# A change to a kernel

A Trainium2 kernel in raw Bass. Each change is traced through the code before it is run; then its result is given, and at the end why.

## The inputs

From the reference program:

~~~python
kernel_name = 'mk_adj_ffn_d2_adj_r2_7bce83'
~~~

The reference program's inputs, by name, type and shape:

~~~text
x: float32 [128, 64, 256]
adj: float32 [128, 64, 64]
nodemask: float32 [128, 64]
L0_gnn_Wqk: float32 [256, 512]
L0_gnn_Wv: float32 [256, 256]
L0_ffn_wg: float32 [256, 8]
L0_ffn_bg: float32 [8]
L0_ffn_w1: float32 [8, 256, 512]
L0_ffn_w3: float32 [8, 256, 512]
L0_ffn_w2: float32 [8, 512, 256]
L1_gnn_W1: float32 [256, 256]
L1_gnn_b1: float32 [256]
L1_gnn_W2: float32 [256, 256]
L1_gnn_b2: float32 [256]
L1_gnn_W3: float32 [256, 256]
L1_gnn_b3: float32 [256]
L1_ffn_Wg: float32 [256, 16]
L1_ffn_bg: float32 [16]
L1_ffn_We: float32 [16, 256, 256]
L1_ffn_be: float32 [16, 256]
~~~

## The kernel

This version passes the check below. Parts that the changes do not touch are left out, as marked.

~~~python
from contextlib import ExitStack
import concourse.bass as bass
from concourse import mybir
from concourse.bass import IndirectOffsetOnAxis, ds
F32 = mybir.dt.float32
F32R = mybir.dt.float32r
I32 = mybir.dt.int32
U32 = mybir.dt.uint32
ALU = mybir.AluOpType
ACT = mybir.ActivationFunctionType
AX = mybir.AxisListType
P = 128
GRAPHS, NODES, D = 128, 64, 256
TOKENS = GRAPHS * NODES
TILES = TOKENS // P
GT = 4
GROUPS = TILES // GT
KD = D // P
E0, F0 = 8, 512
# ... lines 20 to 28 left out
ITEMS = sum(PART_ITEMS)
WEIGHTS = 2 * KD * F0 + KF * D
LOADS = 2 * E0
SPARE = E0
EPS = 1e-5
JITTER2 = 2.0 * 0.01
ATT_SCALE = 1.0 / float(D) ** 0.5
CONST = {}
_at = 0
for _name, _n in (("ident", P), ("before", P), ("ones", P), ("half_of", P), ("own_tile", GT),
                  ("rev0", E0), ("rev1", E1), ("restart0", E0 * PART_T[0]),
                  ("restart1", E0 * PART_T[1]), ("tile_start", max(PART_ITEMS)), ("row", 1),
                  ("spare0", SPARE), ("spare1", SPARE), ("last0", E0), ("last1", E0), ("eps", GT), ("minus_half", GT)):
    CONST[_name] = (_n, _at)
    _at += _n
CONST_COLS = _at
def wait(eng, sem, value):
    if isinstance(value, int) and value <= 0:
        return
    eng.wait_ge(sem, value)
class At:
    def __init__(self, h, parity, shift=0):
        self.n = 2 * h + parity + shift
        self.slot = (parity + shift) % 2
        self.used = h + (parity + shift) // 2
def straight(first, last, body):
    for k in range(first, last):
        body(k // 2, k % 2)
def looped(eng, first, last, body):
    with eng.Fori(first // 2, last // 2, 1) as h:
        body(h, 0)
        body(h, 1)
def program(nc, x, adjT, maskT, wqkT, wv, wg0, bg0, w1, w3, w2, gw, gb, wg1, bg1, we, be, const, out):
    ctx = ExitStack()
    with ctx:
        def sb(name, shape, dt=F32):
            return ctx.enter_context(nc.sbuf_tensor(name, shape, dt))
        def sem(name):
            return ctx.enter_context(nc.semaphore(name))
# ... lines 68 to 71 left out
        xs_dram = [dram(f"xs_dram{part}", (PART_ITEMS[part] + SPARE) * P) for part in range(2)]
# ... lines 73 to 91 left out
        def const_of(name, rows=P):
            n, at = CONST[name]
            return cst[0:rows, at:at + n]
        ident = const_of("ident")
# ... lines 96 to 104 left out
        xin = c(2 * GT * D, "p (s j n) -> p s j n", s=2, j=GT)
        xn = c(2 * GT * D, "p (s j n) -> p s j n", s=2, j=GT)
        tt = c(GT * 2 * D, "p (j a k n) -> p j a k n", j=GT, a=2, k=KD)
        v_sb = c(2 * GT * D, "p (s j n) -> p s j n", s=2, j=GT)
        x1 = c(2 * GT * D, "p (s j n) -> p s j n", s=2, j=GT)
        n1 = c(2 * GT * D, "p (s j n) -> p s j n", s=2, j=GT)
# ... lines 111 to 116 left out
        x2 = c(2 * GT * D, "p (s j n) -> p s j n", s=2, j=GT)
        n2 = c(2 * GT * D, "p (s j n) -> p s j n", s=2, j=GT)
# ... lines 119 to 121 left out
        x3 = c(2 * GT * D, "p (s j n) -> p s j n", s=2, j=GT)
# ... lines 123 to 129 left out
        c = Carve(under_f_end)
        g_sb = c(2 * F0, "p (s n) -> p s n", s=2)
        h_sb = c(2 * F0, "p (s n) -> p s n", s=2)
# ... lines 133 to 138 stand in the diff
        rstd1 = sb("rstd1", [P, GT])
        st2 = sb("st2", [P, GT, 6])
        mv2 = sb("mv2", [P, GT, 2])
        ve2 = sb("ve2", [P, GT])
        rstd2 = sb("rstd2", [P, GT])
# ... lines 144 to 177 left out
        hrelu, n3 = xg[:, 0], xg[:, 1]
# ... lines 179 to 201 left out
        rows_zeroed = sem("rows_zeroed")
        xin_in = [sem(f"xin_in{s}") for s in range(2)]
        adj_in = [sem(f"adj_in{s}") for s in range(2)]
# ... lines 205 to 210 stand in the diff
        xn_done = sem("xn_done")
        st2_done = sem("st2_done")
        mv2_done = sem("mv2_done")
        ve2_done = sem("ve2_done")
        rstd2_done = sem("rstd2_done")
        n1_done = sem("n1_done")
        adj_masked = sem("adj_masked")
        tt_mm = sem("tt_mm")
# ... lines 219 to 221 left out
        w_dot = sem("w_dot")
# ... lines 223 to 233 left out
        n1T_mm = sem("n1T_mm")
# ... lines 235 to 271 left out
        mv3_done = sem("mv3_done")
        ve3_done = sem("ve3_done")
        rstd3_done = sem("rstd3_done")
        n2_done = sem("n2_done")
        a_mm = [sem(f"a_mm{i}") for i in range(3)]
# ... lines 277 to 282 left out
        mv4_done = sem("mv4_done")
        ve4_done = sem("ve4_done")
        rstd4_done = sem("rstd4_done")
        n3_done = sem("n3_done")
        n3T_mm = sem("n3T_mm")
# ... lines 288 to 313 left out
        def _(sp):
            def load(dst, src, done):
                sp.dma_start(dst, src).then_inc(done, 16)
# ... lines 317 to 331 left out
            def load_x(g):
                wait(sp, x_copied, g.n - 1)
                sp.sem_inc(sp_held, 1)
                wait(sp, xn_done, GT * (g.n - 1))
                sp.dma_start(xin[:, g.slot], tokens4(x, g.n)).then_inc(xin_in[g.slot], 16)
            def store_x1(g):
                sp.wait_ge(x1_done, g.n + 1)
                sp.dma_start(tokens4(x1_dram, g.n), x1[:, g.slot]).then_inc(x1_out[g.slot], 16)
            def store_n1(g):
                sp.wait_ge(n1_done, g.n + 1)
                sp.dma_start(tokens4(n1_dram, g.n), n1[:, g.slot]).then_inc(n1_out[g.slot], 16)
            def stage_a(nxt2, nxt, prev):
                def body(h, par):
                    g1, g0 = At(h, par, 1), At(h, par, -1)
                    if nxt:
                        load_adj(g1, adj_in, tt_mm, GT * (g1.n - 1))
                    if nxt2:
                        load_x(At(h, par, 2))
                    if prev:
# ... lines 351 to 353 left out
            load_adj(At(0, 0), adj_in, tt_mm, 0)
            load_x(At(0, 1))
            for dst, src in (
# ... lines 357 to 361 left out
            ):
                load(dst, src, consts_in)
# ... lines 364 to 368 left out
            looped(sp, 2, GROUPS - 2, stage_a(True, True, True))
# ... lines 370 to 388 left out
            for s in range(2):
                sp.wait_ge(x1_out[s], 16 * GROUPS // 2)
                sp.wait_ge(n1_out[s], 16 * GROUPS // 2)
            sp.wait_ge(n1T_mm, 2 * GROUPS)
            def load_c(g):
                wait(sp, x3_done, g.n - 1)
                sp.dma_start(x2[:, g.slot], tokens4(x1_dram, g.n)).then_inc(x2_in[g.slot], 16)
            def load_adj_c(g):
                load_adj(g, adjc_in, a_mm[2], 2 * (g.n - 1))
# ... lines 398 to 400 left out
            looped(sp, 6, FI - 1, stage_f(0, 0))
# ... lines 402 to 415 left out
            looped(sp, FI + 5, FI + 5 + E1, stage_f_we)
            looped(sp, FI + 5 + E1, ITEMS, stage_f(1, 1))
# ... lines 418 to 421 left out
            def stage_c(nxt2, nxt, prev):
                def body(h, par):
                    if nxt:
                        load_adj_c(At(h, par, 1))
                    if nxt2:
                        load_c(At(h, par, 2))
                    if prev:
                        store_out(At(h, par, -1))
                return body
            straight(0, 1, stage_c(True, False, False))
            straight(1, 4, stage_c(True, True, True))
            looped(sp, 4, GROUPS - 2, stage_c(True, True, True))
            straight(GROUPS - 2, GROUPS - 1, stage_c(False, True, True))
            straight(GROUPS - 1, GROUPS + 1, stage_c(False, False, True))
            sp.wait_ge(out_out, 16 * GROUPS)
            for s in range(2):
                sp.wait_ge(n1_out[s], 16 * GROUPS // 2)
                sp.wait_ge(ys_out[s], 16 * ITEMS // 2)
        @blk.gpsimd
        def _(pool):
# ... lines 442 to 452 stand in the diff
                pool.sem_inc(pool_held, 1)
                pool.dma_start(xg[:, q.slot], tokens4(n1_dram, q.n)).then_inc(xg_in[q.slot], 16)
# ... lines 455 to 458 left out
            def scatter(q, turn, part):
                if turn == 0:
                    copy_slots(q)
                    pool.wait_ge(slots_copied, q.n + 1)
                    pool.wait_ge(xg_in[q.slot], 16 * (q.used + 1))
                    pool.sem_inc(pool_held, 1)
# ... lines 465 to 469 left out
            def matrix(w, e):
                src = (w1, w3, w2)[w]
                return src[ds(e, 1), :, :].rearrange("e (k p) n -> p (e k) n", p=P)
# ... lines 473 to 483 left out
            def split(q, slot, w):
                pool.wait_ge(raw_in[w], 16 * (q + 1))
                pool.wait_ge(hi_in[w], 16 * (q + 1))
                pool.sem_inc(pool_held, 1)
                pool.tensor_tensor(in_ring(w_lo, w, slot), w_raw[w], in_ring(w_hi, w, slot).bitcast(F32),
                                   ALU.subtract).then_inc(lo_done, 1)
                if w == 2:
                    pool.wait_ge(lo_done, 3 * (q + 1))
                    pool.sem_inc(w_ready, 1)
            def prepare(q, e, slot, more=True):
                used = pool.value_load(used_at[0:1, ds(q - 2, 1)], min_val=1, max_val=ITEMS + 1)
                pool.wait_ge(y_mm, used)
                pool.sem_inc(pool_held, 1)
# ... lines 497 to 506 left out
            def stage_a(nxt, prev, scat):
                def body(h, par):
                    if scat:
                        q = At(h - SCATTER_FROM // 2, par)
# ... lines 511 to 521 stand in the diff
            straight(-1, 0, stage_a(True, False, 0))
            straight(0, 1, stage_a(True, False, 0))
            for e in range(2):
# ... lines 525 to 531 left out
            looped(pool, 8, SCATTER_FROM, stage_a(True, True, 0))
# ... lines 533 to 559 left out
            def gather_y(g, part):
                wait(pool, x2_done, g.n - 1)
                pool.wait_ge(slots_copied, GROUPS + g.n)
                pool.sem_inc(pool_held, 1)
                copy_slots(g)
                pool.wait_ge(slots_copied, GROUPS + g.n + 1)
                pool.sem_inc(pool_held, 1)
# ... lines 567 to 571 left out
            def gather_be(g):
                pool.wait_ge(expert_ready, g.n + 1)
                wait(pool, out_done, g.n)
                pool.sem_inc(pool_held, 1)
                for j in range(GT):
                    pool.indirect_dma_start(beg[:, j], None, be,
# ... lines 578 to 584 stand in the diff
                        gather_y(At(h, par, 2), part)
                    if prev:
                        gather_be(At(h, par, -1))
# ... lines 588 to 594 stand in the diff
            for s in range(2):
                pool.wait_ge(scattered[s], 2 * GT * 16 * GROUPS // 2)
            for par in range(2):
# ... lines 598 to 606 left out
            straight(0, 1, stage_c(True, True, True, False))
            straight(1, 4, stage_c(True, True, True, True))
            straight(4, FG - 2, stage_c(True, True, True, True))
            for s in range(2):
                pool.wait_ge(ys_out[s], 16 * ITEMS // 2)
            looped(pool, FG - 2, GROUPS - 2, stage_c(True, True, True, True, 1))
            straight(GROUPS - 2, GROUPS - 1, stage_c(False, True, True, True))
            straight(GROUPS - 1, GROUPS, stage_c(False, False, True, True))
            straight(GROUPS, GROUPS + 1, stage_c(False, False, False, True))
        @blk.scalar
        def _(act):
# ... lines 618 to 621 left out
            def mask_adj(g):
                act.wait_ge(adj_in[g.slot], 32 * (g.used + 1))
                act.sem_inc(act_held, 1)
                for j in range(GT):
                    a = adj_sb[:, g.slot, j]
                    act.activation(a, a, ACT.Copy, scale=mask[:, ds(g.n * GT + j, 1)]).then_inc(adj_masked, 1)
            def copy_tt(g, j):
                t = g.n * GT + j
                act.wait_ge(tt_mm, t + 1)
# ... lines 631 to 633 left out
            def copy_v(g, j):
                act.wait_ge(uv_mm, g.n * GT + j + 1)
                if j == 0:
                    wait(act, x1_done, g.n - 1)
                act.activation(v_sb[:, g.slot, j], bank[4 + j % 2][:, 0:D], ACT.Copy).then_inc(v_ready, 1)
            def copy_x(g):
                act.wait_ge(xin_in[g.slot], 16 * (g.used + 1))
                wait(act, n1_done, g.n - 1)
                wait(act, x1_out[g.slot], 16 * g.used)
# ... lines 643 to 648 stand in the diff
            def copy_n1T(g, pair):
                act.wait_ge(n1T_mm, 2 * g.n + pair + 1)
                wait(act, logit_mm, g.n)
                act.activation(n1T[:, 2 * pair:2 * pair + 2].rearrange("p j k n -> p (j k n)"),
                               bank[1][:, :], ACT.Copy).then_inc(n1T_ready, 1)
            def copy_logit(g):
                act.wait_ge(logit_mm, g.n + 1)
                act.sem_inc(act_held, 1)
# ... lines 657 to 662 left out
            def stage_a(nxt, cur, prev, last, route=None):
                def body(h, par):
                    g1, g, gp, gl = (At(h, par, d) for d in (1, 0, -1, -2))
                    if cur:
                        copy_tt(g, 1)
                        copy_v(g, 0)
                    if last:
                        copy_n1T(gl, 0)
                    if prev:
                        exp_w(gp)
                    if cur:
                        copy_tt(g, 2)
                        copy_v(g, 1)
                    if last:
# ... lines 677 to 687 stand in the diff
                        copy_v(g, 3)
                    if nxt:
# ... lines 690 to 697 stand in the diff
            straight(2, 4, stage_a(True, True, True, True))
            looped(act, 4, ROUTE_STEPS[0], stage_a(True, True, True, True))
            for k in range(3):
# ... lines 701 to 708 left out
            for s in range(2):
                act.wait_ge(x1_out[s], 16 * GROUPS // 2)
                act.wait_ge(n1_out[s], 16 * GROUPS // 2)
# ... lines 712 to 732 left out
            straight(0, 1, stage_f(True, False, False))
            straight(1, 2, stage_f(True, True, False))
            straight(2, 4, stage_f(True, True, True))
# ... lines 736 to 741 stand in the diff
                act.wait_ge(a_mm[layer], 2 * g.n + pair + 1)
                act.activation(hT[:, 2 * pair:2 * pair + 2].rearrange("p j k n -> p (j k n)"),
                               bank[pair][:, :], ACT.Copy).then_inc(a_ready[layer], 1)
# ... lines 745 to 748 left out
            def copy_n3T(g, pair):
                act.wait_ge(n3T_mm, 2 * g.n + pair + 1)
                wait(act, out_mm, 2 * (g.n - 1) + pair + 1)
                wait(act, m_done, g.n)
                for b in range(2):
                    ins = act.activation(
                        n3z[:, 2 * pair:2 * pair + 2, :, b, b * NODES:(b + 1) * NODES],
                        bank[4 + pair].rearrange("p (j k n) -> p j k n", j=2, k=KD)
                        [:, :, :, b * NODES:(b + 1) * NODES], ACT.Copy)
                ins.then_inc(n3z_ready, 1)
# ... lines 759 to 765 stand in the diff
                        copy_a(g, 0, 0)
                        copy_a(g, 0, 1)
                        relu(g, 0, 0)
                    if prev:
                        copy_n3T(gp, 0)
                    if cur:
                        relu(g, 0, 1)
                    if prev:
                        copy_n3T(gp, 1)
                    if cur:
                        copy_a(g, 1, 0)
                        copy_a(g, 1, 1)
                        relu(g, 1, 0)
                        relu(g, 1, 1)
                    if prev:
                        exp_lg(gp)
# ... lines 782 to 793 stand in the diff
            pe.wait_ge(early_in, 16 * EARLY)
            for b in range(KD):
                for k in range(KD):
# ... lines 797 to 800 left out
            def adj_and_transposes(g, j):
                t = g.n * GT + j
                pe.wait_ge(adj_masked, t + 1)
                pe.wait_ge(xn_done, t + 1)
                wait(pe, tt_ready, t)
                for k in range(KD):
                    pe.matmul(bank[0][:, k * P:(k + 1) * P], xn[:, g.slot, j, k * P:(k + 1) * P],
                              adj_sb[:, g.slot, j], start=True, stop=True)
                for k in range(KD):
                    mm = pe.transpose(bank[0][:, D + k * P:D + (k + 1) * P],
                                      xn[:, g.slot, j, k * P:(k + 1) * P], ident)
                mm.then_inc(tt_mm, 1)
            def u_and_v(g, j):
                t = g.n * GT + j
                pe.wait_ge(tt_ready, t + 1)
                wait(pe, w_dot, t - 1)
# ... lines 817 to 831 left out
            def n1_transposes(g, pair):
                pe.wait_ge(n1_done, g.n + 1)
                wait(pe, n1T_ready, 2 * g.n + pair)
                for j in range(2):
                    for k in range(KD):
                        mm = pe.transpose(bank[1][:, (j * KD + k) * P:(j * KD + k + 1) * P],
                                          n1[:, g.slot, 2 * pair + j, k * P:(k + 1) * P], ident)
                mm.then_inc(n1T_mm, 1)
# ... lines 840 to 847 left out
            def route_counts(part):
# ... lines 849 to 852 left out
                pe.matmul(bank[7][:, 0:n], const_of("ones"), a, start=True, stop=True).then_inc(counts_mm, 1)
            def route_ranks(part):
# ... lines 855 to 857 left out
                pe.matmul(bank[7][:, 0:n], const_of("before"), a, start=True, stop=True).then_inc(ranks_mm, 1)
            def stage_a(nxt, cur, prev, last, route=False):
                def body(h, par):
                    g1, g, gp, gl = (At(h, par, d) for d in (1, 0, -1, -2))
                    if cur:
                        adj_and_transposes(g, 1)
                        u_and_v(g, 0)
                    if prev:
                        w_to_rows(gp)
                    if last:
                        n1_transposes(gl, 0)
                    if cur:
# ... lines 870 to 873 left out
                    if prev:
                        p_to_columns(gp)
                    if last:
                        n1_transposes(gl, 1)
                    if cur:
# ... lines 879 to 883 left out
                    if nxt:
                        adj_and_transposes(g1, 0)
# ... lines 886 to 905 left out
            pe.sem_inc(y_mm, 1)
            def rows_transposes(i):
                pe.wait_ge(xs_in[i.slot], 16 * (i.used + 1))
# ... lines 909 to 959 left out
            looped(pe, 4, ITEMS, stage_f(True, True, True))
            straight(ITEMS, ITEMS + 1, stage_f(False, True, True))
            straight(ITEMS + 1, ITEMS + 2, stage_f(False, False, True))
            def times_adj(g, layer):
                for pair in range(2):
                    if layer == 0:
                        pe.wait_ge(n2_done, g.n + 1)
                        pe.wait_ge(adjc_in[g.slot], 32 * (g.used + 1))
                        src = n2[:, g.slot]
                        wait(pe, a_ready[2], 2 * (g.n - 1) + pair + 1)
                    else:
                        pe.wait_ge(relu_done[layer - 1], 2 * g.n + pair + 1)
                        src = hrelu
                        pe.wait_ge(a_ready[layer - 1], 2 * g.n + pair + 1)
                    for j in range(2):
                        for k in range(KD):
                            mm = pe.matmul(bank[pair][:, (j * KD + k) * P:(j * KD + k + 1) * P],
                                           src[:, 2 * pair + j, k * P:(k + 1) * P],
                                           adj_sb[:, g.slot, 2 * pair + j], start=True, stop=True)
                    mm.then_inc(a_mm[layer], 1)
# ... lines 980 to 991 left out
            def n3_transposes(g):
                for pair in range(2):
                    pe.wait_ge(n3_done, g.n + 1)
                    wait(pe, n3z_ready, 2 * g.n - 2 + pair + 1)
                    for j in range(2):
                        for k in range(KD):
                            mm = pe.transpose(bank[4 + pair][:, (j * KD + k) * P:(j * KD + k + 1) * P],
                                              n3[:, 2 * pair + j, k * P:(k + 1) * P], ident)
                    mm.then_inc(n3T_mm, 1)
# ... lines 1001 to 1006 left out
            def spread_gate(g):
                pe.wait_ge(spread_done, g.n + 1)
                pe.matmul(bank[4][:, E1:E1 + 2 * GT], const_of("half_of", 2 * GT),
                          spread[:, :, :].rearrange("g a j -> g (a j)"), start=True, stop=True
                          ).then_inc(spread_mm, 1)
            def graph_expert(g, pair):
                pe.wait_ge(expert_ready, g.n + 1)
                wait(pe, ysum_done, 2 * (g.n - 1) + pair + 1)
                pe.sem_inc(pe_held, 1)
# ... lines 1016 to 1024 left out
            def stage_c(cur, prev):
                def body(h, par):
                    g, gp = At(h, par), At(h, par, -1)
                    if cur:
                        times_adj(g, 0)
                        times_w(g, 0)
                    if prev:
                        n3_transposes(gp)
                    if cur:
                        times_adj(g, 1)
                        times_w(g, 1)
                    if prev:
                        graph_logits(gp)
                    if cur:
                        times_adj(g, 2)
                        times_w(g, 2, (0,))
                    if prev:
                        spread_gate(gp)
                    if cur:
                        times_w(g, 2, (1,))
                    if prev:
                        graph_expert(gp, 0)
                        graph_expert(gp, 1)
                return body
            straight(0, 1, stage_c(True, False))
            pe.wait_ge(we_in, 16 * E1)
            pe.wait_ge(y_ready, ITEMS)
            straight(1, 4, stage_c(True, True))
            looped(pe, 4, GROUPS, stage_c(True, True))
            straight(GROUPS, GROUPS + 1, stage_c(False, True))
# ... lines 1055 to 1086 stand in the diff
                dve.tensor_tensor_reduce(u, u, xn[:, g.slot, j], ATT_SCALE, 0.0, ALU.mult, ALU.add,
                                         w_col[:, g.slot, j:j + 1]).then_inc(w_dot, 1)
            def mask_w(g):
                dve.wait_ge(w_dot, GT * (g.n + 1))
                dve.tensor_tensor(w_masked[:, :], w_col[:, g.slot], mask[:, ds(g.n * GT, GT)], ALU.mult
                                  ).then_inc(w_masked_done, 1)
            def sub_max(g):
# ... lines 1094 to 1097 left out
                dve.tensor_tensor(w_sub[:, :, :], rows, w_max[:, :].unsqueeze(2).to_broadcast([GT, 2, NODES]),
                                  ALU.subtract).then_inc(w_sub_done, 1)
            def prob(g):
# ... lines 1101 to 1105 left out
                dve.tensor_tensor(w_prob[:, :, :], w_exp[:, :, :],
                                  w_rcp[:, :].unsqueeze(2).to_broadcast([GT, 2, NODES]), ALU.mult
                                  ).then_inc(w_prob_done, 1)
            def add_x1(g):
# ... lines 1110 to 1115 left out
                for j in range(GT):
                    ins = dve.scalar_tensor_tensor(out=x1[:, g.slot, j], in0=v_sb[:, g.slot, j],
                                                   scalar=p_col[:, j:j + 1], in1=x1[:, g.slot, j],
                                                   op0=ALU.mult, op1=ALU.add)
                ins.then_inc(x1_done, 1)
# ... lines 1121 to 1133 stand in the diff
                ins.then_inc(route_step, 1)
                dve.wait_ge(route_step, steps[0])
            def exp_on_act(part, k):
                dve.sem_inc(route_exp, 1)
                dve.wait_ge(route_exp, 6 * part + 2 * k + 2)
            class Route:
# ... lines 1140 to 1149 left out
                def scores(self):
# ... lines 1151 to 1155 left out
                    step(dve.tensor_tensor(self.a, self.c, self.over_e(self.k), ALU.subtract))
# ... lines 1157 to 1159 left out
                    step(dve.tensor_tensor(self.p, self.b, self.over_e(self.k), ALU.mult))
                def choice(self, c):
                    if c == 0:
                        s = self.p
                    else:
                        step(dve.scalar_tensor_tensor(out=self.c, in0=self.pick[0], scalar=-4.0,
                                                      in1=self.p, op0=ALU.mult, op1=ALU.add))
# ... lines 1167 to 1170 left out
                    step(dve.tensor_tensor(self.a, self.a, self.over_t(const_of("rev0")), ALU.mult))
                    step(dve.tensor_reduce(self.k, self.a, AX.X, ALU.max))
                    step(dve.tensor_tensor(self.pick[c], self.a, self.over_e(self.k), ALU.is_ge))
                    step(dve.tensor_tensor(self.a, self.p, self.over_e(mx), ALU.subtract))
                    exp_on_act(self.part, 1 + c)
                    step(dve.tensor_tensor(self.both, self.p, self.over_e(mx), ALU.max))
                    step(dve.scalar_tensor_tensor(out=self.c, in0=self.both, scalar=JITTER2,
                                                  in1=self.a, op0=ALU.mult, op1=ALU.add))
                    step(dve.scalar_tensor_tensor(out=self.b, in0=self.c, scalar=0.0,
                                                  in1=self.b, op0=ALU.is_ge, op1=ALU.mult))
                    if c == 1:
                        step(dve.tensor_scalar(self.c, self.pick[0], -1.0, 1.0, ALU.mult, ALU.add))
                        step(dve.tensor_tensor(self.b, self.b, self.c, ALU.mult))
# ... lines 1184 to 1191 left out
                def counts(self):
# ... lines 1193 to 1195 left out
                    dve.sem_inc(counts_read, 1)
                    step(dve.tensor_tensor_scan(self.flat(self.b), const_of(f"restart{self.part}"),
                                                self.flat(self.a), 0.0, ALU.mult, ALU.add))
# ... lines 1199 to 1204 left out
                    step(dve.tensor_tensor_scan(n_end[:, :], const_of("ones")[:, 0:E0], n_f[:, :], 0.0,
                                                ALU.mult, ALU.add))
                    step(dve.tensor_tensor(n_base[:, :], n_end[:, :], n_f[:, :], ALU.subtract))
                    spare = const_of(f"spare{self.part}")
                    step(dve.scalar_tensor_tensor(out=pad_f[:, :], in0=count, scalar=const_of("row"),
                                                  in1=n_base[:, :], op0=ALU.add, op1=ALU.add))
                    step(dve.tensor_tensor(pad_ok[:, :], n_end[:, :], pad_f[:, :], ALU.is_gt))
                    step(dve.tensor_tensor(pad_f[:, :], pad_f[:, :], spare, ALU.subtract))
                    step(dve.tensor_tensor(pad_f[:, :], pad_f[:, :], pad_ok[:, :], ALU.mult))
                    step(dve.tensor_tensor(pad_i[:, self.part], pad_f[:, :], spare, ALU.add))
                    step(dve.tensor_tensor(self.flat(self.b), self.flat(self.b), self.flat(self.a), ALU.subtract))
                def places(self):
# ... lines 1217 to 1220 left out
                    dve.sem_inc(rank_read, 1)
                    step(dve.tensor_tensor(row, row, n_base[:, :].unsqueeze(2).to_broadcast([P, E0, self.T]),
                                           ALU.add))
                    for c in range(2):
                        step(dve.tensor_tensor(self.c, self.pick[c], row.rearrange("p e t -> p t e"), ALU.mult))
                        step(dve.tensor_reduce(slot_f[:, 0:self.T], self.c, AX.X, ALU.add))
                        step(dve.tensor_copy(slot_i[:, self.t0:self.t0 + self.T, c], slot_f[:, 0:self.T]))
                    step(dve.tensor_tensor(tile_e[:, 0:items, :],
                                           const_of("tile_start", 1)[:, 0:items].unsqueeze(2)
# ... lines 1230 to 1235 left out
                    step(dve.tensor_scalar(n_used[:, :], n_end[0:1, :], 1.0 / P, float(at + 1), ALU.mult, ALU.add))
                    dve.tensor_tensor(used_at[:, self.part * E0:(self.part + 1) * E0], n_used[:, :],
                                      const_of(f"last{self.part}", 1), ALU.max).then_inc(routed, 1)
# ... lines 1239 to 1241 left out
            def stage_a(nxt, cur, prev, route=None):
                def body(h, par):
                    g1, g, gp = (At(h, par, d) for d in (1, 0, -1))
                    if prev:
                        mask_w(gp)
                    if nxt:
                        stats_x(g1)
                    if prev:
                        sub_max(gp)
                    if cur:
                        dot_w(g, 0)
                    if prev:
# ... lines 1254 to 1261 stand in the diff
                        dot_w(g, 2)
                    if route is not None:
                        route0.piece(route)
                    if prev:
                        stats_x1(gp)
                    if cur:
# ... lines 1268 to 1278 stand in the diff
            for k in range(4):
                straight(ROUTE_STEPS[k], ROUTE_STEPS[k] + 1, stage_a(True, True, True, k))
            straight(ROUTE_STEPS[3] + 1, GROUPS - 1, stage_a(True, True, True))
            straight(GROUPS - 1, GROUPS, stage_a(False, True, True))
            straight(GROUPS, GROUPS + 1, stage_a(False, False, True))
            for s in range(2):
                dve.wait_ge(x1_out[s], 16 * GROUPS // 2)
                dve.wait_ge(n1_out[s], 16 * GROUPS // 2)
            for k in range(5):
                route1.piece(k)
            def add_x2(g, c):
                if c == 0:
                    dve.wait_ge(x2_in[g.slot], 16 * (g.used + 1))
                    dve.wait_ge(yg_in[g.slot], 2 * GT * 16 * (g.used + 1))
                else:
                    dve.wait_ge(half_sum, g.n + 1)
                for j in range(GT):
                    ins = dve.scalar_tensor_tensor(
                        out=x2[:, g.slot, j], in0=yg[:, g.slot, j, c],
                        scalar=weight[:, ds(g.n * GT + j, 1), c],
                        in1=x2[:, g.slot, j], op0=ALU.mult, op1=ALU.add)
                ins.then_inc((half_sum, x2_done)[c], 1)
# ... lines 1301 to 1312 stand in the diff
                                  ALU.subtract).then_inc(xsT_ready, 1)
            def lo_h(i):
                dve.wait_ge(hsT_hi_ready, i.n + 1)
                dve.tensor_tensor(hsT_lo[:, i.slot], bank[0][:, :], hsT_hi[:, i.slot].bitcast(F32),
                                  ALU.subtract).then_inc(hsT_ready, 1)
            def mul_h(i):
# ... lines 1319 to 1321 left out
                dve.tensor_tensor(h_sb[:, i.slot], bank[4 + i.slot][:, :], g_sb[:, i.slot], ALU.mult
                                  ).then_inc(h_done, 1)
            def copy_y(i):
                dve.wait_ge(y_mm, i.n + 2)
                wait(dve, ys_out[i.slot], 16 * i.used)
# ... lines 1327 to 1341 left out
            looped(dve, 8, X2_AT, stage_f(True, True, True))
            add_x2(At(0, 0), 0)
            add_x2(At(0, 0), 1)
            looped(dve, X2_AT, X2_AT + 2, stage_f(True, True, True))
            stats_x2(At(0, 0))
            looped(dve, X2_AT + 2, ITEMS, stage_f(True, True, True))
# ... lines 1348 to 1360 left out
            def add_x3(g):
                dve.wait_ge(b_added[2], 2 * g.n + 2)
                wait(dve, out_done, g.n - 1)
# ... lines 1364 to 1378 stand in the diff
                for b in range(2):
                    ins = dve.tensor_reduce(
                        m_T[:, :, :, b].rearrange("p k j -> p j k"),
                        n3z[:, :, :, b, b * NODES:(b + 1) * NODES], AX.X, ALU.add)
                ins.then_inc(m_done, 1)
            def graph_gate(g):
                at = [0]
                def link(ins):
                    at[0] += 1
                    ins.then_inc(gate_step, 1)
                    dve.wait_ge(gate_step, GATE_STEPS * g.n + at[0])
                dve.wait_ge(lg_mm, g.n + 1)
                link(dve.scalar_tensor_tensor(out=lg[:, :], in0=bank[4][0:2 * GT, 0:E1], scalar=1.0 / NODES,
                                              in1=bg1_sb[:, :], op0=ALU.mult, op1=ALU.add))
                link(dve.tensor_reduce(lg_s[:, 0:1], lg[:, :], AX.X, ALU.max))
                link(dve.tensor_scalar(lg_k[:, :], lg[:, :], lg_s[:, 0:1], None, ALU.subtract))
                link(dve.tensor_scalar(lg[:, :], lg[:, :], lg_s[:, 0:1], None, ALU.is_ge))
                link(dve.tensor_tensor(lg[:, :], lg[:, :], const_of("rev1", 2 * GT), ALU.mult))
                link(dve.tensor_reduce(lg_s[:, 1:2], lg[:, :], AX.X, ALU.max))
                link(dve.tensor_scalar(lg_s[:, 1:2], lg_s[:, 1:2], -1.0, float(E1), ALU.mult, ALU.add))
                dve.wait_ge(lg_exp, g.n + 1)
                link(dve.reciprocal(lg_s[:, 3:4], lg_s[:, 2:3]))
                link(dve.tensor_scalar(spread[:, 0], const_of("own_tile", 2 * GT), lg_s[:, 3:4], None, ALU.mult))
                link(dve.tensor_scalar(spread[:, 1], const_of("own_tile", 2 * GT), lg_s[:, 1:2], None, ALU.mult))
                assert at[0] == GATE_STEPS
                dve.sem_inc(spread_done, 1)
            def take_gate(g):
                dve.wait_ge(spread_mm, g.n + 1)
                wait(dve, out_done, g.n - 1)
                wait(dve, beg_in[g.slot], GT * 16 * g.used)
                dve.tensor_copy(gate[:, g.slot], bank[4][:, E1:E1 + GT])
                dve.tensor_copy(expert[:, g.slot], bank[4][:, E1 + GT:E1 + 2 * GT]).then_inc(expert_ready, 1)
            def finish(g):
                dve.wait_ge(beg_in[g.slot], GT * 16 * (g.used + 1))
# ... lines 1413 to 1420 left out
                for j in range(GT):
                    ins = dve.scalar_tensor_tensor(out=outc[:, j], in0=outc[:, j],
                                                   scalar=gate[:, g.slot, j:j + 1], in1=x3[:, g.slot, j],
                                                   op0=ALU.mult, op1=ALU.add)
                ins.then_inc(out_done, 1)
            def stage_c(nxt, cur, prev):
                def body(h, par):
                    g1, g, gp = (At(h, par, d) for d in (1, 0, -1))
                    if cur:
                        add_bias(g, 0)
                    if nxt:
                        add_x2(g1, 0)
                    if prev:
                        graph_sum(gp)
                    if cur:
                        add_bias(g, 1)
                    if prev:
                        graph_gate(gp)
                    if nxt:
                        add_x2(g1, 1)
                    if prev:
# ... lines 1442 to 1464 stand in the diff
                dve.wait_ge(scattered[s], 2 * GT * 16 * GROUPS // 2)
            straight(0, 1, stage_c(True, True, False))
            straight(1, 4, stage_c(True, True, True))
            looped(dve, 4, GROUPS - 2, stage_c(True, True, True))
            straight(GROUPS - 2, GROUPS - 1, stage_c(True, True, True))
            straight(GROUPS - 1, GROUPS, stage_c(False, True, True))
            straight(GROUPS, GROUPS + 1, stage_c(False, False, True))
def shape_constants():
# ... lines 1473 to 1475 left out
    def put(name, value):
        n, at = CONST[name]
        c[:, at:at + n] = value
    put("ident", i[:, None] == i[None, :])
    put("before", i[:, None] < i[None, :])
    put("ones", 1.0)
    put("half_of", (i[:, None] % 2) == (i[None, :] // NODES))
    put("own_tile", (i[:, None] // 2) == np.arange(GT)[None, :])
    put("rev0", E0 - np.arange(E0))
    put("rev1", E1 - np.arange(E1))
    for part in range(2):
        put(f"restart{part}", np.arange(E0 * PART_T[part]) % PART_T[part] != 0)
        put(f"last{part}", (np.arange(E0) == E0 - 1) * (1 + sum(PART_ITEMS[0:part + 1])))
        put(f"spare{part}", P * (PART_ITEMS[part] + np.arange(SPARE))[None, :] + i[:, None])
    put("tile_start", P * np.arange(max(PART_ITEMS)))
    put("row", i[:, None])
    put("eps", EPS)
    put("minus_half", -0.5)
    return c
def kernel(x, adj, nodemask, L0_gnn_Wqk, L0_gnn_Wv, L0_ffn_wg, L0_ffn_bg, L0_ffn_w1, L0_ffn_w3, L0_ffn_w2,
           L1_gnn_W1, L1_gnn_b1, L1_gnn_W2, L1_gnn_b2, L1_gnn_W3, L1_gnn_b3, L1_ffn_Wg, L1_ffn_bg, L1_ffn_We,
           L1_ffn_be):
    import numpy as np
# ... lines 1499 to 1523 left out
    program(nc, out=out, **args)
    r = run_bass_kernel_spmd(nc, [arrays], core_ids=[0])
    return r.results[0]["out"].reshape(GRAPHS, NODES, D)
~~~

## The check

Each version is built for the chip and then run in the instruction-level simulator with its race detector on. The run must end, and the outputs must be finite and agree with the reference within bounds. A version can fail by a data race, a semaphore race, a deadlock, NaN or inf, wrong values, a read of memory that it has not written, or a refusal by the build. The simulator fills memory that was never written with NaN and refuses most reads of bytes that still belong to an earlier tile.

## Change 1, to the kernel above

~~~diff
--- before.py
+++ after.py
@@ -133,6 +133,8 @@
         xs = c(2 * D, "p (s n) -> p s n", s=2)
         y_sb = c(2 * D, "p (s n) -> p s n", s=2)
         w_raw = [Carve(at)(KD * F0) for at in (we_at - KD * F0, we_end, we_end + KD * F0)]
+        shift1 = sb("shift1", [P, GT])
+        shift2 = sb("shift2", [P, GT])
         st1 = sb("st1", [P, GT, 6])
         mv1 = sb("mv1", [P, GT, 2])
         ve1 = sb("ve1", [P, GT])
@@ -205,6 +207,7 @@
         x1_out = [sem(f"x1_out{s}") for s in range(2)]
         n1_out = [sem(f"n1_out{s}") for s in range(2)]
         st1_done = sem("st1_done")
+        pow1_done, pow2_done, pow3_done, pow4_done = (sem(f"pow{i}_done") for i in range(1, 5))
         mv1_done = sem("mv1_done")
         ve1_done = sem("ve1_done")
         rstd1_done = sem("rstd1_done")
@@ -442,11 +445,14 @@
             pool.memset(adj_sb, 0.0).then_inc(zeroed, 1)
             pool.memset(zero[:, :], 0.0).then_inc(zeroed, 1)
             pool.wait_ge(early_in, 16 * EARLY)
-            def rsqrt(g, mv, mv_sem, ve, ve_sem, rstd, rstd_sem):
+            def rsqrt(g, mv, mv_sem, ve, ve_sem, rstd, pow_sem, shift, rstd_sem):
                 pool.wait_ge(mv_sem, g.n + 1)
                 pool.tensor_tensor(ve[:, :], mv[:, :, 1], const_of("eps"), ALU.add).then_inc(ve_sem, 1)
                 pool.wait_ge(ve_sem, g.n + 1)
-                pool.tensor_tensor(rstd[:, :], ve[:, :], const_of("minus_half"), ALU.pow).then_inc(rstd_sem, 1)
+                pool.tensor_tensor(rstd[:, :], ve[:, :], const_of("minus_half"), ALU.pow).then_inc(pow_sem, 1)
+                pool.wait_ge(pow_sem, g.n + 1)
+                pool.scalar_tensor_tensor(out=shift[:, :], in0=mv[:, :, 0], scalar=-1.0, in1=rstd[:, :],
+                                          op0=ALU.mult, op1=ALU.mult).then_inc(rstd_sem, 1)
             def load_for_scatter(q):
                 wait(pool, scattered[q.slot], 2 * GT * 16 * q.used)
                 pool.wait_ge(n1_out[q.slot], 16 * (q.used + 1))
@@ -511,11 +517,11 @@
                         load_for_scatter(At(h - SCATTER_FROM // 2, par, 1)) if scat == 1 else None
                         scatter(q, 0, 0)
                     if nxt:
-                        rsqrt(At(h, par, 1), mv1, mv1_done, ve1, ve1_done, rstd1, rstd1_done)
+                        rsqrt(At(h, par, 1), mv1, mv1_done, ve1, ve1_done, rstd1, pow1_done, shift1, rstd1_done)
                     if scat:
                         scatter(q, 1, 0)
                     if prev:
-                        rsqrt(At(h, par, -1), mv2, mv2_done, ve2, ve2_done, rstd2, rstd2_done)
+                        rsqrt(At(h, par, -1), mv2, mv2_done, ve2, ve2_done, rstd2, pow2_done, shift2, rstd2_done)
                     if scat:
                         scatter(q, 2, 0)
                 return body
@@ -578,7 +584,7 @@
                                             IndirectOffsetOnAxis(ap=expert[:, g.slot, j:j + 1].bitcast(U32),
                                                                  axis=0)).then_inc(beg_in[g.slot], 16)
             def norm2(g):
-                rsqrt(g, mv1, mv3_done, ve1, ve3_done, rstd1, rstd3_done)
+                rsqrt(g, mv1, mv3_done, ve1, ve3_done, rstd1, pow3_done, shift1, rstd3_done)
             def stage_c(nxt2, nxt, cur, prev, part=0):
                 def body(h, par):
                     if nxt2:
@@ -588,7 +594,7 @@
                     if nxt:
                         norm2(At(h, par, 1))
                     if cur:
-                        rsqrt(At(h, par), mv2, mv4_done, ve2, ve4_done, rstd2, rstd4_done)
+                        rsqrt(At(h, par), mv2, mv4_done, ve2, ve4_done, rstd2, pow4_done, shift2, rstd4_done)
                 return body
             for s in range(2):
                 pool.wait_ge(ys_out[s], 16 * ((FI + 1 - s) // 2))
@@ -643,6 +649,20 @@
                 act.sem_inc(act_held, 1)
                 act.activation(x1[:, g.slot].rearrange("p j n -> p (j n)"),
                                xin[:, g.slot].rearrange("p j n -> p (j n)"), ACT.Copy).then_inc(x_copied, 1)
+            def norm_rows(dst, src, rstd, shift):
+                return [act.activation(dst[:, j], src[:, j], ACT.Identity, scale=rstd[:, j:j + 1],
+                                       bias=shift[:, j:j + 1]) for j in range(GT)]
+            def norm_x(g):
+                act.wait_ge(rstd1_done, g.n + 1)
+                wait(act, tt_mm, GT * (g.n - 1))
+                wait(act, w_dot, GT * (g.n - 1))
+                for ins in norm_rows(xn[:, g.slot], xin[:, g.slot], rstd1, shift1):
+                    ins.then_inc(xn_done, 1)
+            def norm_x1(g):
+                act.wait_ge(rstd2_done, g.n + 1)
+                wait(act, n1_out[g.slot], 16 * g.used)
+                wait(act, n1T_mm, 2 * (g.n - 1))
+                norm_rows(n1[:, g.slot], x1[:, g.slot], rstd2, shift2)[-1].then_inc(n1_done, 1)
             def exp_w(g):
                 act.wait_ge(w_sub_done, g.n + 1)
                 act.activation(w_exp[:, :, :], w_sub[:, :, :], ACT.Exp).then_inc(w_exp_done, 1)
@@ -677,11 +697,12 @@
                         copy_n1T(gl, 1)
                     if cur:
                         copy_tt(g, 3)
+                    if nxt:
+                        norm_x(g1)
+                        mask_adj(g1)
+                    if cur:
+                        copy_v(g, 2)
                         copy_x(g)
-                    if nxt:
-                        mask_adj(g1)
-                    if cur:
-                        copy_v(g, 2)
                     if route is not None:
                         route_exps(0, route)
                     if cur:
@@ -690,8 +711,11 @@
                         copy_tt(g1, 0)
                     if last:
                         copy_logit(gl)
+                    if prev:
+                        norm_x1(gp)
                 return body
             mask_adj(At(0, 0))
+            norm_x(At(0, 0))
             copy_tt(At(0, 0), 0)
             straight(0, 1, stage_a(True, True, False, False))
             straight(1, 2, stage_a(True, True, True, False))
@@ -736,6 +760,15 @@
             looped(act, 4, ITEMS, stage_f(True, True, True))
             straight(ITEMS, ITEMS + 1, stage_f(False, True, True))
             straight(ITEMS + 1, ITEMS + 2, stage_f(False, False, True))
+            def norm_x2(g):
+                act.wait_ge(rstd3_done, g.n + 1)
+                wait(act, a_mm[0], 2 * (g.n - 1))
+                norm_rows(n2[:, g.slot], x2[:, g.slot], rstd1, shift1)[-1].then_inc(n2_done, 1)
+            def norm_x3(g):
+                act.wait_ge(rstd4_done, g.n + 1)
+                wait(act, n3T_mm, 2 * g.n)
+                norm_rows(n3, x3[:, g.slot], rstd2, shift2)[-1].then_inc(n3_done, 1)
+            norm_x2(At(0, 0))
             for s in range(2):
                 act.wait_ge(scattered[s], 2 * GT * 16 * GROUPS // 2)
             def copy_a(g, layer, pair):
@@ -759,7 +792,7 @@
             def exp_lg(g):
                 act.wait_ge(gate_step, GATE_STEPS * g.n + EXP_AFTER)
                 act.activation(lg_e[:, :], lg_k[:, :], ACT.Exp, accum_out=lg_s[:, 2:3]).then_inc(lg_exp, 1)
-            def stage_c(cur, prev):
+            def stage_c(nxt, cur, prev):
                 def body(h, par):
                     g, gp = At(h, par), At(h, par, -1)
                     if cur:
@@ -782,12 +815,18 @@
                     if cur:
                         copy_a(g, 2, 0)
                         copy_a(g, 2, 1)
+                    if nxt:
+                        norm_x2(At(h, par, 1))
+                    if cur:
+                        norm_x3(g)
                 return body
             act.wait_ge(n3z_zeroed, 1)
-            straight(0, 1, stage_c(True, False))
-            straight(1, 4, stage_c(True, True))
-            looped(act, 4, GROUPS, stage_c(True, True))
-            straight(GROUPS, GROUPS + 1, stage_c(False, True))
+            straight(0, 1, stage_c(True, True, False))
+            straight(1, 4, stage_c(True, True, True))
+            looped(act, 4, GROUPS - 2, stage_c(True, True, True))
+            straight(GROUPS - 2, GROUPS - 1, stage_c(True, True, True))
+            straight(GROUPS - 1, GROUPS, stage_c(False, True, True))
+            straight(GROUPS, GROUPS + 1, stage_c(False, False, True))
         @blk.tensor
         def _(pe):
             pe.wait_ge(wqk_in, 16)
@@ -1055,32 +1094,20 @@
         @blk.vector
         def _(dve):
             dve.wait_ge(early_in, 16 * EARLY)
-            def norm_stats(g, src, st, st_sem, mv, mv_sem, used_sem):
+            def norm_stats(g, src, st, st_sem, mv, mv_sem, used_sem, per=1):
                 wait(dve, mv_sem, g.n)
                 for j in range(GT):
                     ins = dve.bn_stats(st[:, j], src[:, j])
                 ins.then_inc(st_sem, 1)
                 dve.wait_ge(st_sem, g.n + 1)
-                wait(dve, used_sem, g.n)
+                wait(dve, used_sem, per * g.n)
                 dve.sem_inc(dve_held, 1)
                 for j in range(GT):
                     ins = dve.bn_aggr(mv[:, j], st[:, j])
                 ins.then_inc(mv_sem, 1)
-            def norm_rows(g, j, dst, src, mv, rstd):
-                return dve.tensor_scalar(dst[:, j], src[:, j], mv[:, j, 0:1], rstd[:, j:j + 1],
-                                         ALU.subtract, ALU.mult)
             def stats_x(g):
                 dve.wait_ge(xin_in[g.slot], 16 * (g.used + 1))
-                norm_stats(g, xin[:, g.slot], st1, st1_done, mv1, mv1_done, xn_group)
-            xn_group = sem("xn_group")
-            def norm_x(g):
-                dve.wait_ge(rstd1_done, g.n + 1)
-                wait(dve, tt_mm, GT * (g.n - 1))
-                wait(dve, w_dot, GT * (g.n - 1))
-                for j in range(GT):
-                    norm_rows(g, j, xn[:, g.slot], xin[:, g.slot], mv1, rstd1).then_inc(xn_done, 1)
-                dve.wait_ge(xn_done, GT * (g.n + 1))
-                dve.sem_inc(xn_group, 1)
+                norm_stats(g, xin[:, g.slot], st1, st1_done, mv1, mv1_done, xn_done, GT)
             def dot_w(g, j):
                 dve.wait_ge(uv_mm, g.n * GT + j + 1)
                 u = bank[2 + j % 2][:, 0:D]
@@ -1121,13 +1148,6 @@
             def stats_x1(g):
                 dve.wait_ge(x1_done, g.n + 1)
                 norm_stats(g, x1[:, g.slot], st2, st2_done, mv2, mv2_done, n1_done)
-            def norm_x1(g):
-                dve.wait_ge(rstd2_done, g.n + 1)
-                wait(dve, n1_out[g.slot], 16 * g.used)
-                wait(dve, n1T_mm, 2 * (g.n - 1))
-                for j in range(GT):
-                    ins = norm_rows(g, j, n1[:, g.slot], x1[:, g.slot], mv2, rstd2)
-                ins.then_inc(n1_done, 1)
             steps = [0]
             def step(ins):
                 steps[0] += 1
@@ -1254,8 +1274,6 @@
                         prob(gp)
                     if cur:
                         dot_w(g, 1)
-                    if nxt:
-                        norm_x(g1)
                     if prev:
                         add_x1(gp)
                     if cur:
@@ -1268,11 +1286,8 @@
                         dot_w(g, 3)
                     if route == 3:
                         route0.piece(4)
-                    if prev:
-                        norm_x1(gp)
                 return body
             stats_x(At(0, 0))
-            norm_x(At(0, 0))
             straight(0, 1, stage_a(True, True, False))
             straight(1, 4, stage_a(True, True, True))
             looped(dve, 4, ROUTE_STEPS[0], stage_a(True, True, True))
@@ -1301,12 +1316,6 @@
             def stats_x2(g):
                 dve.wait_ge(x2_done, g.n + 1)
                 norm_stats(g, x2[:, g.slot], st1, st3_done, mv1, mv3_done, n2_done)
-            def norm_x2(g):
-                dve.wait_ge(rstd3_done, g.n + 1)
-                wait(dve, a_mm[0], 2 * (g.n - 1))
-                for j in range(GT):
-                    ins = norm_rows(g, j, n2[:, g.slot], x2[:, g.slot], mv1, rstd1)
-                ins.then_inc(n2_done, 1)
             def lo_x(i):
                 dve.wait_ge(xsT_hi_ready, i.n + 1)
                 dve.tensor_tensor(xsT_lo[:, i.slot], bank[1][:, 0:D], xsT_hi[:, i.slot].bitcast(F32),
@@ -1364,15 +1373,9 @@
                 dve.tensor_tensor(x3[:, g.slot].rearrange("p j n -> p (j n)"),
                                   hsum.rearrange("p j n -> p (j n)"),
                                   x2[:, g.slot].rearrange("p j n -> p (j n)"), ALU.add).then_inc(x3_done, 1)
-            def norm_x3(g):
+            def stats_x3(g):
                 dve.wait_ge(x3_done, g.n + 1)
                 norm_stats(g, x3[:, g.slot], st2, st4_done, mv2, mv4_done, n3_done)
-            def apply_x3(g):
-                dve.wait_ge(rstd4_done, g.n + 1)
-                wait(dve, n3T_mm, 2 * g.n)
-                for j in range(GT):
-                    ins = norm_rows(g, j, n3, x3[:, g.slot], mv2, rstd2)
-                ins.then_inc(n3_done, 1)
             def graph_sum(g):
                 dve.wait_ge(n3z_ready, 2 * g.n + 2)
                 wait(dve, lg_mm, g.n)
@@ -1442,23 +1445,16 @@
                         take_gate(gp)
                     elif nxt:
                         stats_x2(g1)
-                        norm_x2(g1)
                     if cur:
                         add_bias(g, 2)
                     if nxt and prev:
                         stats_x2(g1)
                     if cur:
                         add_x3(g)
-                    if nxt and prev:
-                        norm_x2(g1)
-                    if cur:
-                        norm_x3(g)
+                        stats_x3(g)
                     if prev:
                         finish(gp)
-                    if cur:
-                        apply_x3(g)
                 return body
-            norm_x2(At(0, 0))
             dve.wait_ge(w_ready, LOADS)
             for s in range(2):
                 dve.wait_ge(ys_out[s], 16 * ITEMS // 2)
~~~

### Trace

1. The hunks in order.
- Allocations: `shift1` and `shift2`, `[P, GT]` F32, 16 bytes per partition each.
- Semaphores: `pow1_done` to `pow4_done` arrive; `xn_group` goes later.
- Pool `rsqrt`: pow now signals `pow_sem`; a new `scalar_tensor_tensor` writes `shift = -mean*rstd` and signals `rstd_sem`. Four call sites change.
- ACT: `norm_x`, `norm_x1`, `norm_x2`, `norm_x3` arrive as Identity activations. `copy_x(g)` moves behind `copy_v(g, 2)`. `stage_c` gains `nxt`.
- DVE: the four normalizers leave, `norm_stats` gains `per`, and `norm_x3` becomes `stats_x3`.

2. Are the Pool operands legal and ordered? `mv`, `rstd` and `shift` are SBUF, so the ban on PSUM is not touched. `ve` goes to pow through `ve_sem`; `rstd` goes to the new operation through `pool.wait_ge(pow_sem, g.n + 1)`. The four calls use four separate pow semaphores, all starting at 0, so group 0 in phase C waits for 1 on `pow3_done`, not on an old count. `rstd_sem` is raised by the last operation, which covers both tables. The Trainium skill does not say whether Pool accepts this particular opcode; its tensor form and ALU operations are ordinary. This remains a small build risk.

3. Does the ACT form compute the same value? The Trainium skill's ScalarE page gives `func(scale * in + bias)` with scale and bias as immediates or `[128,1]` pointers. Identity yields `x*rstd - mean*rstd`, equal to `(x-mean)*rstd` up to fp32 rounding. `scale=rstd[:, j:j + 1]` and `bias=shift[:, j:j + 1]` are `[128,1]` F32.

4. Can `mv1`, `rstd1` or `shift1` be overwritten early? For g=1, `bn_aggr` waits `xn_done >= 4*1`. Four increments mean all of `norm_x(0)` finished; it followed `rstd1_done >= 1`, hence Pool's read of `mv1`. Pool writes `rstd1` for g=1 only after `mv1_done >= 2`, also behind those four. At g=8 the value is 32, at the last group 4*(GROUPS-1). The same holds for set 2 with `n1_done >= g`. The former `xn_group` count is fully replaced by GT times g.

5. Same tables across phases: DVE waits all `x1_out` and `n1_out` before stage F. The last n1 store needs the last `norm_x1`, which follows the last `norm_x` on strict-FIFO ACT. Thus `stats_x2(0)`, whose `n2_done` wait is 0, is safe, and `stats_x3(0)` likewise.

6. `xn` slots: `norm_x(2)` writes slot 0 and waits `tt_mm >= 4`, `w_dot >= 4`: every PE and DVE use of group 0. At g=9 both are 32. Does `dot_w`, which lost the DVE writer as neighbour, still see `xn`? It waits `uv_mm`; PE's `u_and_v` follows `tt_ready`, whose copy follows `tt_mm`, and the matmul waited `xn_done, t + 1`. The chain is complete. `xin` reaches ACT through DVE's `xin_in` wait, `mv1_done` and `rstd1_done`; its reload waits both `x_copied >= n-1` and `xn_done >= 4(n-1)`, covering the slot's last group n-2.

7. `x1` and `n1`: `copy_x(g)` overwrites the slot of g-2 after `n1_done >= g-1`, which is `norm_x1(g-2)`, plus the printed `x1_out` wait. `norm_x1(g)` waits `n1_out` for g.used stores and `n1T_mm >= 2(g-1)`, so g-2 has left both DMA and PE. `copy_x(g)` still stands before `copy_v(g, 3)`, so even if the omitted waits in `add_x1` use only `v_ready`, the last v implies the copy.

8. Could phase A form a cycle? Start: SP's loads, DVE `stats_x(0)`, Pool stage -1 with n = -2+1+1 = 0, ACT `norm_x(0)`. In stage g, ACT needs `rstd1_done >= g+2`. DVE supplies `stats_x(g+1)` near its start; that needs `xn_done >= 4(g+1)`, made by ACT in stage g-1, and an xin load made in SP stage g-1 after `copy_x(g-1)`. Pool's previous stage holds `rsqrt` of g-2, fed by DVE stage g-1. No edge points to ACT's own later work.
PE's `adj_and_transposes(g1, 0)` needs `norm_x(g1)`, which waits only for group g-1's dots. The closing `norm_x1(g-1)` needs `stats_x1(g-1)`, whose reuse wait is `n1_done >= g-1`, met by stage g-1. `copy_x(g)` needs SP's x1 store of g-2, and SP's preceding load needs `copy_x(g-1)`: also earlier. The body of some routing lines is omitted; on ACT the routing exps stay before `norm_x1`, so DVE's `exp_on_act` does not wait behind a statistic it has yet to make.

9. Phase C, does losing DVE order expose `x2`? `load_c(g)` waits `x3_done >= g-1`, meaning `add_x3(g-2)`. That waits `b_added[2] >= 2(g-2)+2`, downstream of `times_adj(g-2, 0)`, which waited `n2_done >= g-1`. Hence `norm_x2(g-2)` has read x2. For load 2: x3 count 1, b_added 2, n2_done 1. The `n2` rewrite waits `a_mm[0] >= 2(g-1)`, which retires g-2.

10. `x3` and `n3`: `add_x3(g)` waits `out_done >= g-1`; output g-2 depends on gate, logits, `n3T_mm` and `n3_done >= g-1`, so ACT's read is over. `n3` is a view of `xg`; ACT waits both `scattered` semaphores before its first `norm_x3`. Its rewrite waits `n3T_mm >= 2g`, all transposes through g-1. `n2`'s carve offset is left out and is not guessed at.

11. Phase C progress: before `norm_x2(g+1)`, ACT has issued `copy_a(g, 2, ...)`, so PE can reach `spread_gate(g-1)`, DVE `take_gate`, and Pool `gather_be` before `norm2`. `stats_x2(g+1)` waits `n2_done >= g+1`, supplied in the prior stage. `stats_x3(g)` waits `n3_done >= g`, supplied by ACT's stage g-1. Stage 0 uses the `elif nxt` branch: `n2_done >= 1` comes from the initial `norm_x2(0)`. ACT trips are 0, 1-3, 4 to GROUPS-3, GROUPS-2 with `nxt`, GROUPS-1 without, GROUPS only prev: each group normalized once. Pool's `norm2(0)` lies in omitted lines, but the old DVE caller required the same signal at the same point.

12. Weighing: no race, cycle or wrong count follows from the printed lines. The riskiest new access is ACT reading `x2` in `norm_x2`, because DVE program order used to protect it; `pe.wait_ge(n2_done, g.n + 1)` feeding `b_added[2]` and then `x3_done` closes it. Leftover risks are the Pool opcode and the omitted carve. The forecast is a pass.

Verdict before the run: it passes the check (chance of passing: 83 in 100).

### Result

The version was refused by the build.

~~~text
ValueError: I-573: Engine Pool is invalid for TensorScalarPtr instruction. Must be DVE. A scalar_tensor_tensor runs only on the Vector engine (DVE), and the compiler refuses the program. Use nc.vector.scalar_tensor_tensor
  line 528, in _: straight(-1, 0, stage_a(True, False, 0))
  line 56, in straight: body(k // 2, k % 2)
  line 520, in body: rsqrt(At(h, par, 1), mv1, mv1_done, ve1, ve1_done, rstd1, pow1_done, shift1, rstd1_done)
  line 454, in rsqrt: pool.scalar_tensor_tensor(out=shift[:, :], in0=mv[:, :, 0], scalar=-1.0, in1=rstd[:, :],
~~~

## Trying a fix

The message is I-573, a build refusal: `scalar_tensor_tensor` becomes a TensorScalarPtr instruction, which Pool may not run. Its line 454 is the new operation in `rsqrt`; line 520 is the phase A call with `pow1_done`, reached through lines 56 and 528. Steps 2 and 12 left the opcode as a risk. All four `rsqrt` calls share this one definition. A repair can put `-mean*rstd` in `shift` on Pool, using the `tensor_tensor` form that already builds there. Printed constants offer `minus_half`, so `mean*(-0.5)`, times `rstd`, added to itself, gives the value. Each read of an intermediate needs a wait, hence three increments of `pow_sem` per group. No constant column, buffer or DVE work is added, and `rstd_sem` still follows both tables.

~~~diff
--- before.py
+++ after.py
@@ -451,7 +451,9 @@
                 pool.wait_ge(ve_sem, g.n + 1)
                 pool.tensor_tensor(rstd[:, :], ve[:, :], const_of("minus_half"), ALU.pow).then_inc(pow_sem, 1)
-                pool.wait_ge(pow_sem, g.n + 1)
-                pool.scalar_tensor_tensor(out=shift[:, :], in0=mv[:, :, 0], scalar=-1.0, in1=rstd[:, :],
-                                          op0=ALU.mult, op1=ALU.mult).then_inc(rstd_sem, 1)
+                pool.tensor_tensor(shift[:, :], mv[:, :, 0], const_of("minus_half"), ALU.mult).then_inc(pow_sem, 1)
+                pool.wait_ge(pow_sem, 3 * g.n + 2)
+                pool.tensor_tensor(shift[:, :], shift[:, :], rstd[:, :], ALU.mult).then_inc(pow_sem, 1)
+                pool.wait_ge(pow_sem, 3 * g.n + 3)
+                pool.tensor_tensor(shift[:, :], shift[:, :], shift[:, :], ALU.add).then_inc(rstd_sem, 1)
             def load_for_scatter(q):
                 wait(pool, scattered[q.slot], 2 * GT * 16 * q.used)
~~~

Only `tensor_tensor` remains in `rsqrt`, so the opcode refusal goes. For group 0 the waits are 2 and 3, for group 1 they are 5 and 6, matching three increments a group on each of four semaphores. Halving and doubling are exact for ordinary values. The early write of `shift` stays behind `mv_sem`, hence behind ACT's previous reads. The build stopped before simulation, so a race or carve overlap from the moved normalizers may still show; a pass remains likelier. Chance of passing: 74 in 100.

The patched version passed the check.

The run confirms that the build accepts `tensor_tensor` in place of the refused form and that the check finds no race or wrong value; the patched version was not run on a chip. The patch cures the fault and keeps `shift` on Pool. It gives up the single fused operation: three `tensor_tensor` now stand in its place. The whole `scalar_tensor_tensor` could instead move to DVE, the message's own suggestion, at the price of one more operation there and of a wait for `rstd`.

## Why change 1 failed

The deciding rule comes from the message: a `scalar_tensor_tensor` runs only on the Vector engine. It depends on the opcode and the engine together, so the build refuses the program before any semaphore value or data matters. Before the change, DVE normalized with its own `tensor_scalar`, with subtract and mult, and Pool's `rsqrt` needed only two `tensor_tensor` operations, so this opcode was never asked of Pool.

On a chip. The build refuses this version, so no program exists and nothing reaches a chip.

The trace in hindsight. Step 2 went wrong. From SBUF operands and "ordinary" ALU operations it inferred that the opcode was only a "small build risk", though legality hangs on the opcode and the engine together. Step 12 kept the doubt, still ranked an ordering chain as the riskiest access, and forecast a pass.

The printed code gave a warning: in the printed lines of the kernel before the change, Pool's compute is `memset` and `tensor_tensor`, while every `scalar_tensor_tensor` stands under `dve`, as in `add_x1`, `add_x2` and `finish`. That contrast is a hint, not proof; the rule itself had to be known.

On ordering, steps 4 and 9 hold: the table reuse behind `xn_done` and `n1_done`, and the protection of `x2`. The patched version keeps the ACT and DVE lines of the change as they were and passed the check.

To carry over. When a change puts a compute instruction on an engine, Pool or another, check that this opcode is allowed there before tracing its operands and semaphores; a `scalar_tensor_tensor` belongs on the Vector engine, whatever its ALU operations.
